# A change to a kernel

A Trainium2 kernel in raw Bass. Each change is traced through the code before it is run; then its result is given, and at the end why.

## The inputs

From the reference program:

~~~python
kernel_name = 'mk_flamingo_gated_d1_seqx_r4_5e74d6'
~~~

The reference program's inputs, by name, type and shape:

~~~text
x: float32 [4, 512, 512]
ctx_2048: float32 [4, 512, 512]
g_xattn: float32 [1]
g_ffn: float32 [1]
L0_xattn_w: float32 [512]
L0_xattn_u: float32 [512]
L0_ffn_ln1_w: float32 [512]
L0_ffn_ln2_w: float32 [512]
L0_ffn_Wq: float32 [512, 512]
L0_ffn_Wk: float32 [512, 512]
L0_ffn_Wv: float32 [512, 512]
L0_ffn_Wo: float32 [512, 512]
L0_ffn_A: float32 [512, 16]
L0_ffn_B: float32 [16, 2048]
L0_ffn_W_in_base: float32 [2048, 512]
L0_ffn_W_up_base: float32 [2048, 512]
L0_ffn_W_down: float32 [512, 2048]
~~~

## The kernel

This version passes the check below. Parts that the changes do not touch are left out, as marked.

~~~python
from contextlib import ExitStack
import numpy as np
import concourse.bass as bass
import concourse.mybir as mybir
F32, F32R, BF16 = mybir.dt.float32, mybir.dt.float32r, mybir.dt.bfloat16
ALU, ACT, AX = mybir.AluOpType, mybir.ActivationFunctionType, mybir.AxisListType
NB, T, D = 4, 512, 512
FF, R, H = 2048, 16, 16
HD = D // H
P = 128
TB, DB = T // P, D // P
NF = FF // P
G = H // 4
VW = 32
GA = H * R + R
LN_EPS, RMS_EPS = 1e-5, 1e-6
MASKED = -1e30
SM_SCALE = float(1.0 / np.sqrt(np.float32(HD)))
MOD_SCALE = 0.1
BONUS_LOW, SHIFT_LOW = -70.0, -40.0
DGE_SCRATCH = 1024
DVE_OWN_PER_BATCH = 46
E_AT = [0, 640, 1024, 512]
S_STEPS = [[(0, 3)], [(P, 2), (0, 0)], [(0, 1)]]
ST_STEPS = [[(0, 0)], [(P, 1), (0, 3)], [(0, 2)]]
ST_E = [(0, 512), (512, 512), (1024, 256)]
STEPS = 6 * G
LAG = 8
PROJ_AT = {1: -2, 2: 3, 3: 10}
ROUND_AT = {1: (0, 2), 2: (5, 7), 3: (13, 15)}
LOW_AT = {1: (1, 2, 3, 5, 6, 7, 9, 9), 2: (11, 12, 13, 15, 16, 17, 19, 20), 3: (28, 29, 30, 31, 32, 33, 34, 35)}
NORM_LAG = LAG + 9
BASE_AT = 4
TWO_PAIRS = 17
VALUE_BANK = [6, 7, 7, 6]
VALUE_AT = {2: 2, 3: 3}
HB = [6, 7, 4, 5]
H_ORDER = [2, 3, 0, 1]
st_bank = lambda m: 0 if m >= TWO_PAIRS and m % 2 else 2
KEYS_AT, SCANS_AT, RECIP_AT = [2, 3, 5, 6], [3, 4, 6, 7], [(3, 4), (5, 5), (6, 7), (8, 8)]
Y_AT, NORM2_AT = 9, 13
def flamingo_layer(nc, x, ctxT, w4, u4, gates, ln1, ln2, wqT, wkT, wv, wo, a4, b_mod, w_gu, w_down, out):
    es = ExitStack()
    with es:
        top = [nc.sbuf_base + (-nc.sbuf_base) % 64]
        def place(name, shape, dt, at=None):
            size = int(np.prod(shape[1:])) * (2 if dt == BF16 else 4)
            size += -size % 64
            off = top[0] if at is None else at[0]
            if at is None:
                top[0] += size
            else:
                at[0] += size
                assert at[0] <= at[1], name
            return nc.alloc_sbuf_tensor_at(name, shape, dt, offset=off)
        def region(size):
            at = top[0]
            top[0] += size
            return [at, at + size]
        def sem(name):
            return es.enter_context(nc.semaphore(name))
# ... lines 62 to 85 left out
        v_aug = place("v_aug", [P, TB, H, VW], F32)
        k_st = [place(f"k_st{i}", [P, 4, T], F32R) for i in range(3)]
        base_at = region(8192)
        raw_b = place("raw_b", [5 * R, FF], F32, list(base_at))
# ... lines 90 to 104 left out
        var_epsb = place("var_epsb", [P, TB], F32)
        rstdb = place("rstdb", [P, TB], F32)
        vr = place("vr", [P, TB], F32)
        ms_eps = place("ms_eps", [P, TB], F32)
        rms = place("rms", [P, TB], F32)
        hn_scale = place("hn_scale", [P, TB], F32)
        gr = place("gr", [P, TB], F32)
        base_mul = place("base_mul", [P, TB], F32)
        base_add = place("base_add", [P, TB], F32)
        mx = place("mx", [P, TB, 4], F32)
        nmc = place("nmc", [P, TB, 8], F32)
        nmrow = place("nmrow", [8, T], F32R)
        pvs = place("pvs", [P, T], F32)
        rl = place("rl", [P, TB, 4], F32)
        pvn = place("pvn", [P, TB, 4, R], F32)
        modp = place("modp", [P, G, TB, R], F32)
        modsum = place("modsum", [P, TB, R], F32)
        modt = place("modt", [P, TB, R], F32)
        h_a = place("h_a", [P, TB, R], F32)
        t_mod = place("t_mod", [P, TB, R], F32)
        tcols = place("tcols", [P, TB, 5 * R], F32)
        t_s = place("t_s", [5 * R, T], F32R)
        wide = region(24576 + 2 * 8192)
        e_at = [wide[0] + 16384, wide[1]]
        r2 = [wide[0], wide[0] + 24576]
# ... lines 130 to 141 left out
        r1a = list(r1)
        q_st = [place(f"q_st{i}", [P, 4, T], F32R, r1a) for i in range(3)]
        e_row = [place("e_row0", [P, 4, 1280], F32, r1a), place("e_row1", [P, 4, 1280], F32, e_at)]
        vT = place("vT", [P, DB, T], F32, r1)
        kexp = [place(f"kexp{i}", [P, T], F32, r1 if i < 2 else first_at) for i in range(4)]
        kv = [place(f"kv{i}", [P, T], F32, r1 if i < 2 else first_at) for i in range(4)]
        p_run = place("p_run", [P, T + 1], F32, r1)
        q_run = place("q_run", [P, T + 1], F32, r1)
# ... lines 150 to 158 left out
        ps = es.enter_context(nc.psum_tensor("ps", [P, 8, 512], F32))
        TPB = 7
        w_ld, woa_ld, b_ld = sem("w_ld"), sem("woa_ld"), sem("b_ld")
        small_ld, v_ld = sem("small_ld"), sem("v_ld")
        x_ld = [sem(f"x_ld{i}") for i in range(TB)]
        gu_ld = [sem(f"gu_ld{i}") for i in range(2)]
        d_ld = [sem(f"d_ld{i}") for i in range(2)]
        rep_ld = [sem(f"rep_ld{i}") for i in range(G)]
        nm_ld = [sem(f"nm_ld{i}") for i in range(G)]
        base_free = sem("base_free")
        const_rdy, prep_rdy, pool_own = sem("const_rdy"), sem("prep_rdy"), sem("pool_own")
        decay_rdy, ones_rdy = sem("decay_rdy"), sem("ones_rdy")
        woa_ps, ga_ps, woa_sb, wscaled, wsplit_hi, wsplit_lo, ga_hi, ga_lo = (sem(n) for n in (
            "woa_ps", "ga_ps", "woa_sb", "wscaled", "wsplit_hi", "wsplit_lo", "ga_hi", "ga_lo"))
        stats1, rstd1, xn_rdy, xnT_ps, kt_rdy, kexp_rdy, kv_rdy, recip_rdy, yT_rdy, yT_ps, x1_rdy = (sem(n) for n in (
            "stats1", "rstd1", "xn_rdy", "xnT_ps", "kt_rdy", "kexp_rdy", "kv_rdy", "recip_rdy", "yT_rdy", "yT_ps", "x1_rdy"))
        stats2, rstd2, ms2, rms2, hn_rdy, base_rdy, hnT_ps, hn_hi, hn_lo, h_hi, h_lo = (sem(n) for n in (
            "stats2", "rstd2", "ms2", "rms2", "hn_rdy", "base_rdy", "hnT_ps", "hn_hi", "hn_lo", "h_hi", "h_lo"))
        qk_ps, qk_hi, qk_lo, va_ps, va_sb, s_ps, smax_rdy, nmc_rdy, nm_ps, nmrow_rdy = (sem(n) for n in (
            "qk_ps", "qk_hi", "qk_lo", "va_ps", "va_sb", "s_ps", "smax_rdy", "nmc_rdy", "nm_ps", "nmrow_rdy"))
        st_ps, exp_rdy, pv_ps, pvs_rdy, pvT_ps, pvT_used, modsum_rdy, modt_rdy, t_rdy, tT_ps, tT_rdy = (sem(n) for n in (
            "st_ps", "exp_rdy", "pv_ps", "pvs_rdy", "pvT_ps", "pvT_used", "modsum_rdy", "modt_rdy", "t_rdy", "tT_ps", "tT_rdy"))
        gu_hi, gu_lo, wd_hi, wd_lo, gate_ps, up_ps, down_ps, th_rdy, gsil_rdy, prod_rdy, act_hi, act_lo, mlp_ps, fin_rdy = (sem(n) for n in (
            "gu_hi", "gu_lo", "wd_hi", "wd_lo", "gate_ps", "up_ps", "down_ps", "th_rdy", "gsil_rdy", "prod_rdy", "act_hi", "act_lo", "mlp_ps", "fin_rdy"))
        dve_own = sem("dve_own")
        f32 = lambda ap: ap.bitcast(F32)
        blk = lambda i: slice(i * P, (i + 1) * P)
        quad = lambda j: slice(32 * j, 32 * j + 32)
        k_of = lambda cb, first: kexp[cb if first else cb % 2][:]
        kv_of = lambda cb, first: kv[cb if first else cb % 2][:]
        block = es.enter_context(nc.Block())
        @block.sync
        def _(sp):
            def load_x(n):
                for tb in range(TB):
                    sp.dma_start(x_sb[:, tb, :], x[bass.ds(n, 1), blk(tb), :].rearrange("o p d -> (o p) d")).then_inc(x_ld[tb], 16)
            def load_v(n):
                sp.dma_start(vT[:], ctxT[bass.ds(n, 1), :, :].rearrange("o (cb p) t -> p (o cb) t", p=P)).then_inc(v_ld, 16)
            def load_gu(f):
                sp.dma_start(raw_gu[f % 2][:], w_gu[f]).then_inc(gu_ld[f % 2], 16)
            def load_d(f):
                sp.dma_start(raw_d[f % 2][:], w_down[blk(f), :]).then_inc(d_ld[f % 2], 16)
            load_x(0)
            for dst, src in ((w_sb, w4), (u_sb, u4), (gates_sb, gates), (ln1_sb, ln1), (ln2_sb, ln2)):
                sp.dma_start(dst[:], src).then_inc(small_ld, 16)
            load_v(0)
            sp.dma_start(raw_wo[:], wo.rearrange("(ot p) j -> p ot j", p=P)).then_inc(woa_ld, 16)
            sp.dma_start(a_sb[:], a4.rearrange("(ot p) r -> p ot r", p=P)).then_inc(woa_ld, 16)
            sp.dma_start(raw_wv[:], wv.rearrange("(jt p) d -> p jt d", p=P)).then_inc(woa_ld, 16)
            sp.dma_start(raw_wq[:], wqT.rearrange("(db p) j -> p db j", p=P)).then_inc(w_ld, 16)
            sp.dma_start(raw_wk[:], wkT.rearrange("(db p) j -> p db j", p=P)).then_inc(w_ld, 16)
            sp.wait_ge(const_rdy, 2)
            for row in (0, 2 * R, 4 * R):
                sp.dma_start(raw_b[row:row + R, :], b_mod).then_inc(b_ld, 16)
            for f in range(2):
                load_gu(f)
                load_d(f)
            def batch(b, last):
                def replicate(g):
                    sp.wait_ge(qk_hi, b * 8 * G + 8 * g + 4)
                    sp.dma_start(f32(q_st[g % 3][64:96, :, :]), f32(q_st[g % 3][0:32, :, :])).then_inc(rep_ld[g], 16)
                    sp.wait_ge(qk_hi, b * 8 * G + 8 * g + 8)
                    sp.dma_start(f32(k_st[g % 3][32:64, :, :]), f32(k_st[g % 3][0:32, :, :])).then_inc(rep_ld[g], 16)
                def maxima(g):
                    sp.wait_ge(nmrow_rdy, b * G + g + 1)
                    for c in range(2):
                        sp.dma_start(f32(q_st[g % 3][96 + c:97 + c, :, :]), f32(nmrow[4 * c:4 * c + 4, :])).then_inc(nm_ld[g], 16)
                replicate(0)
                replicate(1)
                maxima(0)
                replicate(2)
                maxima(1)
                replicate(3)
                maxima(2)
                maxima(3)
                if not last:
                    sp.wait_ge(pv_ps, (b + 1) * G)
                    load_x(b + 1)
                for f in (2, 3):
                    sp.wait_ge(gu_lo, b * NF + f - 1)
                    load_gu(f)
                sp.wait_ge(wd_lo, b * NF + 1)
                load_d(2)
                if not last:
                    load_v(b + 1)
                for f in range(NF):
                    if f + 4 < NF + 2 and not (last and f + 4 >= NF):
                        sp.wait_ge(gu_lo, b * NF + f + 3)
                        load_gu((f + 4) % NF)
                    if f + 3 < NF + 2 and not (last and f + 3 >= NF):
                        sp.wait_ge(wd_lo, b * NF + f + 2)
                        load_d((f + 3) % NF)
                for tb in range(TB):
                    sp.wait_ge(fin_rdy, b * TB + tb + 1)
                    sp.dma_start(out[bass.ds(b, 1), blk(tb), :].rearrange("o p d -> (o p) d"), base[:, tb, :]).then_inc(base_free, 16)
            with sp.Fori(0, NB - 1) as b:
                batch(b, False)
            batch(NB - 1, True)
            sp.wait_ge(base_free, 64 * (NB + 1))
        @block.gpsimd
        def _(pool):
# ... lines 260 to 280 left out
            def rstd_of_x(n):
                pool.wait_ge(stats1, n + 1)
                pool.tensor_tensor(rstd[:], var_eps[:], minus_half[:], ALU.pow).then_inc(rstd1, 1)
            def weigh_values(n, cb, first=False):
                if cb == 0:
                    pool.wait_ge(v_ld, 16 * (n + 1))
                pool.wait_ge(kexp_rdy, n * DB + cb + 1)
                pool.tensor_tensor(kv_of(cb, first), k_of(cb, first), vT[:, cb, :], ALU.mult).then_inc(kv_rdy, 1)
            def product(n, cb, first=False):
                pool.wait_ge(recip_rdy, n * DB + cb + 1)
                pool.tensor_tensor(yT[:, cb, :], kv_of(cb, first), k_of(cb, first), ALU.mult).then_inc(yT_rdy, 1)
            def scales_of_x1(n):
                pool.wait_ge(stats2, n + 1)
                pool.tensor_tensor(rstdb[:], var_epsb[:], minus_half[:], ALU.pow).then_inc(rstd2, 1)
                pool.wait_ge(ms2, n + 1)
                pool.tensor_tensor(rms[:], ms_eps[:], minus_half[:], ALU.pow).then_inc(rms2, 1)
            def low_gu(b, f):
                pool.wait_ge(gu_hi, b * NF + f + 1)
                pool.tensor_tensor(gu_s[f % 2][1][:], raw_gu[f % 2][:], f32(gu_s[f % 2][0][:]), ALU.subtract).then_inc(gu_lo, 1)
            def low_d(b, f):
                pool.wait_ge(wd_hi, b * NF + f + 1)
                pool.tensor_tensor(wd_s[f % 2][1][:], raw_d[f % 2][:], f32(wd_s[f % 2][0][:]), ALU.subtract).then_inc(wd_lo, 1)
            rstd_of_x(0)
            pool.wait_ge(rstd1, 1)
            for i in range(3):
                pool.memset(f32(k_st[i][96:98, :, :]), 1.0).then_inc(ones_rdy, 1)
            pool.wait_ge(ones_rdy, 3)
            for cb in range(DB):
                weigh_values(0, cb, True)
            def low_qk(i, db):
                raw, dst = ((raw_wq, wq_s), (raw_wk, wk_s))[i]
                pool.wait_ge(wsplit_hi, DB * i + db + 1)
                pool.tensor_tensor(dst[1][:, db, :], raw[:, db, :], f32(dst[0][:, db, :]), ALU.subtract).then_inc(wsplit_lo, 1)
            product(0, 0, True)
            product(0, 1, True)
# ... lines 316 to 325 left out
            pool.wait_ge(rms2, 1)
            pool.tensor_tensor(b_s[4 * R:5 * R, :], raw_b[4 * R:5 * R, :], f32(b_s[4 * R:5 * R, :]), ALU.subtract).then_inc(base_free, 64)
            pool.wait_ge(base_free, 64)
            def batch(b, last):
                low_gu(b, 0)
                low_gu(b, 1)
                low_d(b, 0)
                for f in range(NF):
                    if f + 2 < NF:
                        low_gu(b, f + 2)
                    if f + 1 < NF:
                        low_d(b, f + 1)
                    if not last:
                        if f == 0:
                            rstd_of_x(b + 1)
                        for cb in range(DB):
                            if f == KEYS_AT[cb]:
                                weigh_values(b + 1, cb)
                            if f == RECIP_AT[cb][1]:
                                product(b + 1, cb)
                        if f == NORM2_AT:
                            scales_of_x1(b + 1)
# ... lines 348 to 351 left out
        def _(act):
# ... lines 353 to 356 left out
            def kexp_step(n, cb, first=False):
                act.wait_ge(kt_rdy, n * DB + cb + 1)
                act.activation(k_of(cb, first), k_of(cb, first), ACT.Exp, bias=shift[:, cb:cb + 1]).then_inc(kexp_rdy, 1)
# ... lines 360 to 363 left out
            for j in range(4):
                op = act.activation(woa[quad(j), :, R * j:R * j + R], ps[quad(j), 0, 0:DB * R].rearrange("p (t r) -> p t r", r=R), ACT.Copy)
            op.then_inc(woa_sb, 1)
            act.wait_ge(w_ld, 32)
            for raw in (raw_wq, raw_wk):
                for db in range(DB):
                    act.activation(raw[:, db, :], raw[:, db, :], ACT.Copy, scale=ln1_sb[:, db:db + 1]).then_inc(wscaled, 1)
            for i, (raw, dst) in enumerate(((raw_wq, wq_s), (raw_wk, wk_s))):
                for db in range(DB):
                    act.wait_ge(wscaled, DB * i + db + 1)
                    act.activation(dst[0][:, db, :], raw[:, db, :], ACT.Copy).then_inc(wsplit_hi, 1)
            act.wait_ge(b_ld, 48)
            act.activation(b_s[:], raw_b[:], ACT.Copy).then_inc(wsplit_hi, 1)
            act.wait_ge(ga_ps, 1)
            for db in range(DB):
                act.activation(ga_s[0][:, db, 0:H * R], ps[:, 2 + db // 2, 256 * (db % 2):256 * (db % 2) + 256], ACT.Copy,
                               scale=ln1_sb[:, db:db + 1])
                act.activation(ga_s[0][:, db, H * R:GA], a_sb[:, db, :], ACT.Copy, scale=ln2_sb[:, db:db + 1]).then_inc(ga_hi, 1)
            def normed(n):
                for db in range(DB):
                    act.wait_ge(hnT_ps, n * DB + db + 1)
                    act.activation(hn_s[0][:, db, :], ps[:, HB[db], :], ACT.Copy).then_inc(hn_hi, 1)
                for db in H_ORDER:
                    act.wait_ge(hn_lo, n * DB + db + 1)
                    act.activation(h_s[0][:, db, :], ps[:, HB[db], :], ACT.Copy, scale=ln2_sb[:, db:db + 1]).then_inc(h_hi, 1)
            normed(0)
            def split_gu(b, f):
                act.wait_ge(gu_ld[f % 2], (b * NF + f - f % 2) * 8 + 16)
                if f >= 2:
                    act.wait_ge(up_ps, b * NF + f - 1)
                act.activation(gu_s[f % 2][0][:], raw_gu[f % 2][:], ACT.Copy).then_inc(gu_hi, 1)
            def split_d(b, f):
                act.wait_ge(d_ld[f % 2], (b * NF + f - f % 2) * 8 + 16)
                if f >= 2:
                    act.wait_ge(down_ps, b * (NF - 1) + f - 1)
                act.activation(wd_s[f % 2][0][:], raw_d[f % 2][:], ACT.Copy).then_inc(wd_hi, 1)
            def batch(b, last):
                def make_base():
                    act.wait_ge(base_free, 64 * (b + 1))
                    for tb in range(TB):
                        op = act.activation(base[:, tb, :], x_sb[:, tb, :], ACT.Identity, scale=base_mul[:, tb:tb + 1], bias=base_add[:, tb:tb + 1])
                    op.then_inc(base_rdy, 1)
                def minus_max_rows(g):
                    act.wait_ge(nm_ps, b * G + g + 1)
                    if g >= 1:
                        act.wait_ge(nm_ld[g - 1], 32 * (b + 1))
                    act.activation(nmrow[:], ps[0:8, TPB, :], ACT.Copy).then_inc(nmrow_rdy, 1)
                def qk_round(g, i):
                    act.wait_ge(qk_ps, b * 2 * G + 2 * g + i + 1)
                    if g >= 3 and i == 0:
                        act.wait_ge(st_ps, b * STEPS + 6 * (g - 2))
                    for j in range(4):
                        act.activation((q_st, k_st)[i][g % 3][0:32, j, :], ps[quad(j), 4 + i, :], ACT.Copy).then_inc(qk_hi, 1)
                def values(tb):
                    act.wait_ge(va_ps, b * TB + tb + 1)
                    bank = VALUE_BANK[tb]
                    act.activation(v_aug[:, tb, :, 0:R], ps[:, bank, 0:H * R].rearrange("p (h r) -> p h r", r=R), ACT.Copy)
                    act.activation(h_a[:, tb, :], ps[:, bank, H * R:GA], ACT.Copy).then_inc(va_sb, 1)
                def exps(m):
                    g, s, pr = m // 6, m % 6 // 2, m % 2
                    act.wait_ge(st_ps, b * STEPS + m + 1)
                    if m == 6:
                        act.wait_ge(base_rdy, b + 1)
                    if m % 6 == 0 and g >= 2:
                        act.wait_ge(pv_ps, b * G + g - 1)
                    at, width = ST_E[s]
                    act.activation(e_row[g % 2][:, 2 * pr:2 * pr + 2, at:at + width], ps[:, st_bank(m):st_bank(m) + 2, 0:width],
                                   ACT.Exp, scale=SM_SCALE).then_inc(exp_rdy, 1)
                def weighted(g):
                    act.wait_ge(pv_ps, b * G + g + 1)
                    if g >= 1:
                        act.wait_ge(pvT_ps, b * G + g)
                    act.activation(pvs[:], ps[:, 6, :], ACT.Copy).then_inc(pvs_rdy, 1)
                qk_round(0, 0)
                qk_round(0, 1)
                values(0)
                values(1)
                for n in range(STEPS + LAG):
                    if n == BASE_AT:
                        make_base()
                    if n % 6 == 0 and 6 <= n <= STEPS:
                        minus_max_rows(n // 6 - 1)
                    m = n - LAG
                    if m >= 0:
                        exps(m)
                    for g, at in ROUND_AT.items():
                        for i in range(2):
                            if n == at[i]:
                                qk_round(g, i)
                    for tb, at in VALUE_AT.items():
                        if n == at + 1:
                            values(tb)
                    if m >= 6 and m % 6 == 0:
                        weighted(m // 6 - 1)
                    if n in (STEPS - 4, STEPS - 2):
                        split_gu(b, (n - STEPS + 4) // 2)
                weighted(G - 1)
                split_d(b, 0)
                act.wait_ge(modsum_rdy, b + 1)
                act.activation(modt[:], modsum[:], ACT.Tanh).then_inc(modt_rdy, 1)
                for f in range(NF):
# ... lines 465 to 467 left out
                    if f >= 2:
                        act.wait_ge(down_ps, b * (NF - 1) + f - 1)
                    act.activation(act_s[f % 2][0][:], prod[:], ACT.Copy).then_inc(act_hi, 1)
                    if f + 2 < NF:
                        split_gu(b, f + 2)
                    if f + 1 < NF:
                        split_d(b, f + 1)
                    if not last and f in KEYS_AT:
                        kexp_step(b + 1, KEYS_AT.index(f))
                if not last:
                    normed(b + 1)
# ... lines 479 to 482 left out
        def _(dve):
            own = {"base": 0, "n": 0}
            def mine(op):
                own["n"] += 1
                op.then_inc(dve_own, 1)
            def settled():
                dve.wait_ge(dve_own, own["base"] + own["n"])
            def moments(stats, mean, var):
                settled()
                mine(dve.tensor_tensor(half_diff[:], stats[:, :, 1], stats[:, :, 4], ALU.subtract))
                mine(dve.tensor_tensor(mean[:], stats[:, :, 1], stats[:, :, 4], ALU.add))
                mine(dve.tensor_tensor(var[:], stats[:, :, 2], stats[:, :, 5], ALU.add))
                settled()
                mine(dve.scalar_tensor_tensor(half_diff[:], half_diff[:], 0.25, half_diff[:], ALU.mult, ALU.mult))
                mine(dve.tensor_scalar(mean[:], mean[:], 0.5, None, ALU.mult))
                settled()
                mine(dve.scalar_tensor_tensor(var[:], var[:], 1.0 / D, half_diff[:], ALU.mult, ALU.add))
                settled()
            def norm1(n, first):
                for tb in range(TB):
                    dve.wait_ge(x_ld[tb], 16 * (n + 1))
                    op = dve.bn_stats(bn6[:, tb, :], x_sb[:, tb, :])
                mine(op)
                moments(bn6, mean, var)
                dve.tensor_scalar(var_eps[:], var[:], LN_EPS, None, ALU.add).then_inc(stats1, 1)
            def norm1_apply(n, first):
                dve.wait_ge(rstd1, n + 1)
                if not first:
                    dve.wait_ge(hnT_ps, n * DB)
                for tb in range(TB):
                    op = dve.tensor_scalar(norm[:, tb, :], x_sb[:, tb, :], mean[:, tb:tb + 1], rstd[:, tb:tb + 1],
                                           ALU.subtract, ALU.mult)
                op.then_inc(xn_rdy, 1)
            def keys(n, cb, first, bank=TPB):
                dve.wait_ge(xnT_ps, n * DB + cb + 1)
                if cb == 0 and not first:
                    dve.wait_ge(pv_ps, n * G)
                if cb >= 2 and not first:
                    dve.wait_ge(yT_rdy, n * DB + cb - 1)
                dve.scalar_tensor_tensor(k_of(cb, first), steps[:], neg_wp[:, cb:cb + 1], ps[:, bank, :],
                                         ALU.mult, ALU.add).then_inc(kt_rdy, 1)
            def scans(n, cb, first=False):
                if cb == 0:
                    dve.memset(p_run[:, 0:1], 0.0)
                    dve.memset(q_run[:, 0:1], 0.0)
                a = decay[:, cb:cb + 1].broadcast_to([P, T])
                dve.wait_ge(kv_rdy, n * DB + cb + 1)
                k, kv_ = k_of(cb, first), kv_of(cb, first)
                dve.tensor_tensor_scan(q_run[:, 1:T + 1], a, k, 0.0, ALU.mult, ALU.add)
                mine(dve.tensor_tensor_scan(p_run[:, 1:T + 1], a, kv_, 0.0, ALU.mult, ALU.add))
                settled()
                dve.scalar_tensor_tensor(k, q_run[:, 0:T], rho[:, cb:cb + 1], k, ALU.mult, ALU.add)
                mine(dve.scalar_tensor_tensor(kv_, p_run[:, 0:T], rho[:, cb:cb + 1], kv_, ALU.mult, ALU.add))
            def recips(n, cb, half=None, first=False):
                settled()
                at = slice(0, T) if half is None else slice(half * T // 2, (half + 1) * T // 2)
                op = dve.reciprocal(k_of(cb, first)[:, at], k_of(cb, first)[:, at])
                if half == 0:
                    mine(op)
                else:
                    op.then_inc(recip_rdy, 1)
            def residual1(n, tb, bank=TPB):
                dve.wait_ge(yT_ps, n * TB + tb + 1)
                dve.scalar_tensor_tensor(x_sb[:, tb, :], ps[:, bank, :], gate_t[:, 0:1], x_sb[:, tb, :],
                                         ALU.mult, ALU.add).then_inc(x1_rdy, 1)
                dve.wait_ge(x1_rdy, n * TB + tb + 1)
                mine(dve.bn_stats(bn6b[:, tb, :], x_sb[:, tb, :]))
            def norm2(n):
# ... lines 551 to 566 left out
                for tb in range(TB):
                    op = dve.tensor_scalar(norm[:, tb, :], x_sb[:, tb, :], meanb[:, tb:tb + 1], hn_scale[:, tb:tb + 1],
                                           ALU.subtract, ALU.mult)
                op.then_inc(hn_rdy, 1)
            norm1(0, True)
# ... lines 572 to 574 left out
            settled()
            mine(dve.tensor_tensor(bonus[:], u_sb[:], neg_wp[:], ALU.subtract))
            settled()
            mine(dve.tensor_scalar(bonus[:], bonus[:], BONUS_LOW, None, ALU.max))
# ... lines 579 to 590 left out
            for db in range(DB):
                dve.scalar_tensor_tensor(ga_s[1][:, db, 0:H * R], ps[:, 2 + db // 2, 256 * (db % 2):256 * (db % 2) + 256],
                                         ln1_sb[:, db:db + 1], f32(ga_s[0][:, db, 0:H * R]), ALU.mult, ALU.subtract)
                dve.scalar_tensor_tensor(ga_s[1][:, db, H * R:GA], a_sb[:, db, :], ln2_sb[:, db:db + 1],
                                         f32(ga_s[0][:, db, H * R:GA]), ALU.mult, ALU.subtract).then_inc(ga_lo, 1)
            for tb in range(TB):
                residual1(0, tb, 4 + tb)
            norm2(0)
            own_prologue = own["n"]
            def normed(n):
                for db in range(DB):
                    dve.wait_ge(hn_hi, n * DB + db + 1)
                    dve.tensor_tensor(hn_s[1][:, db, :], ps[:, HB[db], :], f32(hn_s[0][:, db, :]), ALU.subtract).then_inc(hn_lo, 1)
                for i, db in enumerate(H_ORDER):
                    dve.wait_ge(h_hi, n * DB + i + 1)
                    dve.scalar_tensor_tensor(h_s[1][:, db, :], ps[:, HB[db], :], ln2_sb[:, db:db + 1], f32(h_s[0][:, db, :]),
                                             ALU.mult, ALU.subtract).then_inc(h_lo, 1)
            def finish(b):
                for tb in range(TB):
                    dve.wait_ge(mlp_ps, b * TB + tb + 1)
                    dve.scalar_tensor_tensor(base[:, tb, :], ps[:, tb, :], half_gate[:], base[:, tb, :],
                                             ALU.mult, ALU.add).then_inc(fin_rdy, 1)
            normed(0)
            def batch(b, last):
                own["base"], own["n"] = own_prologue + b * DVE_OWN_PER_BATCH, 0
                def qk_low(g, i, heads=range(4)):
                    st, at = ((q_st, 32), (k_st, 64))[i]
                    for j in heads:
                        dve.wait_ge(qk_hi, b * 8 * G + 8 * g + 4 * i + j + 1)
                        op = dve.tensor_tensor(st[g % 3][at:at + 32, j, :], ps[quad(j), 4 + i, :], f32(st[g % 3][0:32, j, :]), ALU.subtract)
                    if 3 in heads:
                        op.then_inc(qk_lo, 1)
                def maxima(n):
                    g, s, pr = n // 6, n % 6 // 2, n % 2
                    if n % 6 == 0 and g >= 1:
                        dve.wait_ge(nmc_rdy, b * G + g)
                    for i in range(2):
                        j = 2 * pr + i
                        dve.wait_ge(s_ps, 2 * (b * STEPS + n) + i + 1)
                        for at, qb in S_STEPS[s]:
                            op = dve.reduce_max(mx[:, qb, j:j + 1], ps[:, i, at:at + (qb + 1) * P], AX.X)
                        op.then_inc(smax_rdy, 1)
                        for lg, at in LOW_AT.items():
                            for c in range(8):
                                if at[c] == 2 * n + i:
                                    qk_low(lg, c // 4, (c % 4,))
                def minus_max(g):
                    dve.wait_ge(smax_rdy, 2 * (b * STEPS + 6 * g + 6))
                    if g >= 1:
                        dve.wait_ge(nm_ps, b * G + g)
                    mine(dve.tensor_scalar(nmc[:, :, 0:4].bitcast(F32R), mx[:], -1.0, None, ALU.mult))
                    settled()
                    dve.scalar_tensor_tensor(nmc[:, :, 4:8], mx[:], -1.0, nmc[:, :, 0:4], ALU.mult, ALU.subtract).then_inc(nmc_rdy, 1)
                def weighted(g):
                    dve.wait_ge(pvT_ps, b * G + g + 1)
                    pvT = ps[:, TPB, :].rearrange("p (q j c) -> p q j c", q=TB, j=4)
                    mine(dve.reciprocal(rl[:], pvT[:, :, :, R]))
                    settled()
                    for qb in range(TB):
                        op = dve.tensor_tensor(pvn[:, qb, :, :], pvT[:, qb, :, 0:R], rl[:, qb, :].unsqueeze(2).broadcast_to([P, 4, R]), ALU.mult)
                    op.then_inc(pvT_used, 1)
                    dve.wait_ge(pvT_used, b * G + g + 1)
                    mine(dve.reduce_sum(modp[:, g, :, :], pvn[:].rearrange("p q j r -> p q r j"), AX.X))
                qk_low(0, 0)
                qk_low(0, 1)
                for n in range(STEPS + LAG):
                    if n < STEPS:
                        maxima(n)
                    if n % 6 == 5 and n < STEPS:
                        minus_max(n // 6)
                    if n >= NORM_LAG and (n - NORM_LAG) % 6 == 0:
                        weighted((n - NORM_LAG) // 6)
                weighted(G - 1)
                settled()
                dve.reduce_sum(modsum[:], modp[:].rearrange("p g q r -> p q r g"), AX.X).then_inc(modsum_rdy, 1)
                dve.wait_ge(modt_rdy, b + 1)
                mine(dve.scalar_tensor_tensor(t_mod[:], modt[:], MOD_SCALE, h_a[:], ALU.mult, ALU.mult))
                settled()
                dve.tensor_copy(tcols[:, :, 0:R].bitcast(F32R), t_mod[:])
                mine(dve.tensor_copy(tcols[:, :, 4 * R:5 * R].bitcast(F32R), t_mod[:]))
                settled()
                dve.tensor_tensor(tcols[:, :, 2 * R:3 * R], t_mod[:], tcols[:, :, 0:R], ALU.subtract).then_inc(t_rdy, 1)
                dve.wait_ge(tT_ps, b + 1)
                dve.tensor_copy(t_s[:], ps[0:5 * R, TPB, :]).then_inc(tT_rdy, 1)
                for f in range(NF):
# ... lines 676 to 684 left out
                    dve.wait_ge(act_hi, b * NF + f + 1)
                    dve.tensor_tensor(act_s[f % 2][1][:], prod[:], f32(act_s[f % 2][0][:]), ALU.subtract).then_inc(act_lo, 1)
                    if not last:
                        n = b + 1
# ... lines 689 to 692 left out
                        for cb in range(DB):
                            if f == RECIP_AT[cb][1] and RECIP_AT[cb][0] < f:
                                recips(n, cb, 1)
                        for cb in range(DB):
# ... lines 697 to 700 left out
                        for cb in range(DB):
                            if f == RECIP_AT[cb][0]:
                                recips(n, cb, 0 if RECIP_AT[cb][1] > f else None)
                        if f in KEYS_AT and f not in SCANS_AT:
                            keys(n, KEYS_AT.index(f), False)
                        if Y_AT <= f < Y_AT + TB:
                            residual1(n, f - Y_AT)
# ... lines 708 to 717 left out
        def _(pe):
            def split_matmul(dst, w_hi, w_lo, m_hi, m_lo, start, stop):
                pe.matmul(dst, w_hi, m_hi, start=start, stop=False)
                pe.matmul(dst, w_hi, m_lo, start=False, stop=False)
                return pe.matmul(dst, w_lo, m_hi, start=False, stop=stop)
            def keys_T(n, cb, bank=TPB, shared=True):
                pe.wait_ge(xn_rdy, n + 1)
                if cb >= 1 and shared:
                    pe.wait_ge(kt_rdy, n * DB + cb)
                for tb in range(TB):
                    op = pe.transpose(ps[:, bank, blk(tb)], norm[:, tb, blk(cb)], ident[:])
                op.then_inc(xnT_ps, 1)
            def rows_y(n, tb, bank=TPB, shared=True):
                pe.wait_ge(yT_rdy, (n + 1) * DB)
                if tb >= 1 and shared:
                    pe.wait_ge(x1_rdy, n * TB + tb)
                for cb in range(DB):
                    op = pe.transpose(ps[:, bank, blk(cb)], yT[:, cb, blk(tb)], ident[:])
                op.then_inc(yT_ps, 1)
            def normed_T(n, db):
                pe.wait_ge(hn_rdy, n + 1)
                for tb in range(TB):
                    op = pe.transpose(ps[:, HB[db], blk(tb)], norm[:, tb, blk(db)], ident[:])
                op.then_inc(hnT_ps, 1)
# ... lines 742 to 758 left out
            for db in range(DB):
                normed_T(0, db)
            pe.wait_ge(wsplit_lo, 2 * DB)
            pe.wait_ge(ones_rdy, 3)
            pe.wait_ge(const_rdy, 8)
            def batch(b, last):
                def project(g, i, dbs=range(DB)):
                    w = (wq_s, wk_s)[i]
                    if g == 0:
                        pe.wait_ge(h_lo, b * DB + i + 1)
                    elif 0 in dbs:
                        pe.wait_ge(qk_lo, b * 2 * G + 2 * (g - 1) + i + 1)
                    for db in dbs:
                        op = split_matmul(ps[:, 4 + i, :], w[0][:, db, blk(g)], w[1][:, db, blk(g)], hn_s[0][:, db, :], hn_s[1][:, db, :],
                                          db == 0, db == DB - 1)
                    if DB - 1 in dbs:
                        op.then_inc(qk_ps, 1)
                def values(tb):
                    if tb < 2:
                        pe.wait_ge(h_lo, b * DB + 2 + tb + 1)
                    else:
                        pe.wait_ge(va_sb, b * TB + 2)
                    for db in range(DB):
                        op = split_matmul(ps[:, VALUE_BANK[tb], 0:GA], hn_s[0][:, db, blk(tb)], hn_s[1][:, db, blk(tb)],
                                          ga_s[0][:, db, :], ga_s[1][:, db, :], db == 0, db == DB - 1)
                    op.then_inc(va_ps, 1)
                def scores(n):
                    g, s, pr = n // 6, n % 6 // 2, n % 2
                    if n % 6 == 0:
                        pe.wait_ge(rep_ld[g], 32 * (b + 1))
                        pe.wait_ge(qk_lo, b * 2 * G + 2 * g + 2)
                    for i in range(2):
                        j = 2 * pr + i
                        if n >= 1:
                            pe.wait_ge(smax_rdy, 2 * (b * STEPS + n) + i - 1)
                        for at, qb in S_STEPS[s]:
                            w = (qb + 1) * P
                            pe.matmul(ps[:, i, at:at + w], q_st[g % 3][0:96, j, blk(qb)], k_st[g % 3][0:96, j, 0:w], start=True, stop=False)
                            op = pe.matmul(ps[:, i, at + w - P:at + w], identb[:], mask_qk[:], start=False, stop=True)
                        op.then_inc(s_ps, 1)
                def scores_T(m):
                    g, s, pr = m // 6, m % 6 // 2, m % 2
                    if m % 6 == 0:
                        pe.wait_ge(nm_ld[g], 32 * (b + 1))
                    if m == TWO_PAIRS:
                        pe.wait_ge(smax_rdy, 2 * (b + 1) * STEPS)
                    elif m >= 1:
                        pe.wait_ge(exp_rdy, b * STEPS + (m if m < TWO_PAIRS else m - 1))
                    for at, kb in ST_STEPS[s]:
                        w = T - kb * P
                        for i in range(2):
                            pe.matmul(ps[:, st_bank(m) + i, at:at + w], k_st[g % 3][0:98, 2 * pr + i, blk(kb)],
                                      q_st[g % 3][0:98, 2 * pr + i, kb * P:T], start=True, stop=False)
                        for i in range(2):
                            op = pe.matmul(ps[:, st_bank(m) + i, at:at + P], identb[:], mask_kq[:], start=False, stop=True)
                    op.then_inc(st_ps, 1)
                def maxima_T(g):
                    pe.wait_ge(nmc_rdy, b * G + g + 1)
                    if g == 0:
                        pe.wait_ge(va_sb, b * TB + 3)
                    else:
                        pe.wait_ge(nmrow_rdy, b * G + g)
                    if g >= 2:
                        pe.wait_ge(pvT_used, b * G + g - 1)
                    for qb in range(TB):
                        op = pe.transpose(ps[0:8, TPB, blk(qb)], nmc[:, qb, :], ident[:])
                    op.then_inc(nm_ps, 1)
                def weigh(g):
                    pe.wait_ge(exp_rdy, b * STEPS + 6 * g + 6)
                    if g == 0:
                        pe.wait_ge(va_sb, (b + 1) * TB)
                    else:
                        pe.wait_ge(pvs_rdy, b * G + g)
                    for kb in range(TB):
                        w = T - kb * P
                        for j in range(4):
                            op = pe.matmul(ps[quad(j), 6, kb * P:T], v_aug[:, kb, 4 * g + j, :], e_row[g % 2][:, j, E_AT[kb]:E_AT[kb] + w],
                                           start=kb == 0, stop=kb == TB - 1)
                    op.then_inc(pv_ps, 1)
                def weighed_T(g):
                    pe.wait_ge(pvs_rdy, b * G + g + 1)
                    pe.wait_ge(nmrow_rdy, b * G + min(g + 2, G))
                    if g == G - 1:
                        pe.wait_ge(pvT_used, b * G + g)
                    for qb in range(TB):
                        op = pe.transpose(ps[:, TPB, blk(qb)], pvs[:, blk(qb)], ident[:])
                    op.then_inc(pvT_ps, 1)
                def gate(f, dbs=range(DB)):
                    if 0 in dbs:
                        if f == 0:
                            pe.wait_ge(qk_lo, (b + 1) * 2 * G)
                        elif f >= 2:
                            pe.wait_ge(prod_rdy, b * NF + f - 1)
                        pe.wait_ge(gu_lo, b * NF + f + 1)
                    for db in dbs:
                        split_matmul(ps[:, 4 + (2 * f) % 3, :], gu_s[f % 2][0][:, blk(db)], gu_s[f % 2][1][:, blk(db)],
                                     h_s[0][:, db, :], h_s[1][:, db, :], db == 0, False)
                def gate_mod(f):
                    if f == 0:
                        pe.wait_ge(base_free, 64)
                        pe.wait_ge(tT_rdy, b + 1)
                    pe.matmul(ps[:, 4 + (2 * f) % 3, :], b_s[:, blk(f)], t_s[:], start=False, stop=True).then_inc(gate_ps, 1)
                def up(f, dbs=range(DB)):
                    if f >= 1:
                        pe.wait_ge(gsil_rdy, b * NF + f)
                    for db in dbs:
                        op = split_matmul(ps[:, 4 + (2 * f + 1) % 3, :], gu_s[f % 2][0][:, D + db * P:D + (db + 1) * P],
                                          gu_s[f % 2][1][:, D + db * P:D + (db + 1) * P],
                                          h_s[0][:, db, :], h_s[1][:, db, :], db == 0, db == DB - 1)
                    if DB - 1 in dbs:
                        op.then_inc(up_ps, 1)
                def down(f):
                    pe.wait_ge(act_lo, b * NF + f + 1)
                    pe.wait_ge(wd_lo, b * NF + f + 1)
                    for tb in range(TB):
                        op = split_matmul(ps[:, tb, :], act_s[f % 2][0][:, blk(tb)], act_s[f % 2][1][:, blk(tb)],
                                          wd_s[f % 2][0][:], wd_s[f % 2][1][:], f == 0, f == NF - 1)
                        if f == NF - 1:
                            op.then_inc(mlp_ps, 1)
                    if f < NF - 1:
                        op.then_inc(down_ps, 1)
# ... lines 880 to 884 left out
                values(1)
                for n in range(min(PROJ_AT.values()), STEPS + LAG):
                    if 0 <= n < STEPS:
                        scores(n)
                    if n % 6 == 0 and 6 <= n <= STEPS:
                        maxima_T(n // 6 - 1)
                    for g, at in PROJ_AT.items():
                        if at <= n < at + 4:
                            project(g, (n - at) // 2, ((0, 1), (2, 3))[(n - at) % 2])
                    for tb, at in VALUE_AT.items():
                        if n == at:
                            values(tb)
                    m = n - LAG
                    if m == STEPS - 6:
                        gate(0)
                    if m >= 0:
# ... lines 901 to 943 left out
def kernel(x, ctx_2048, g_xattn, g_ffn, L0_xattn_w, L0_xattn_u, L0_ffn_ln1_w, L0_ffn_ln2_w, L0_ffn_Wq, L0_ffn_Wk,
# ... lines 945 to 963 left out
    args = [nc.dram_tensor(k, v.shape, F32, kind="ExternalInput").ap() for k, v in arrays.items()]
    args.append(nc.dram_tensor("out_dram", (NB, T, D), F32, kind="ExternalOutput").ap())
# ... lines 966 to 968 left out
~~~

## The check

Each version is built for the chip and then run in the instruction-level simulator with its race detector on. The run must end, and the outputs must be finite and agree with the reference within bounds. A version can fail by a data race, a semaphore race, a deadlock, NaN or inf, wrong values, a read of memory that it has not written, or a refusal by the build. The simulator fills memory that was never written with NaN and refuses most reads of bytes that still belong to an earlier tile. The race detector takes semaphore waits and drains, with what follows from them, as order. Queue order serves between TensorE's matmuls and transposes, except in the row-tile case below; on another engine it does not order a compute instruction's write after an earlier compute instruction's read, whatever the distance. It also counts as data races, when nothing orders them, two engines on one PSUM bank and 32-partition quadrant, reads included; two matmuls from different row tiles of one tiling mode into one bank and quadrant; and two Pool instructions in which different Q7 cores both read or both write the same 16 partitions, the cores being counted from each operand's start partition. A wait on an engine's compute instruction covers its earlier compute instructions. Most reads of SBUF or PSUM bytes last written under another tensor's name are refused, padding included.

## Change 1, to the kernel above

~~~diff
--- before.py
+++ after.py
@@ -27,8 +27,9 @@
 STEPS = 6 * G
 LAG = 8
 PROJ_AT = {1: -2, 2: 3, 3: 10}
+STAGE_AT = {1: (0, 2), 2: (5, 7), 3: (12, 14)}
 ROUND_AT = {1: (0, 2), 2: (5, 7), 3: (13, 15)}
-LOW_AT = {1: (1, 2, 3, 5, 6, 7, 9, 9), 2: (11, 12, 13, 15, 16, 17, 19, 20), 3: (28, 29, 30, 31, 32, 33, 34, 35)}
+LOW_AT = {1: (1, 3), 2: (6, 8), 3: (12, 14)}
 NORM_LAG = LAG + 9
 BASE_AT = 4
 TWO_PAIRS = 17
@@ -114,6 +115,8 @@
         mx = place("mx", [P, TB, 4], F32)
         nmc = place("nmc", [P, TB, 8], F32)
         nmrow = place("nmrow", [8, T], F32R)
+        qk_hi4 = place("qk_hi4", [P, T], F32R)
+        qk_lo4 = [place(f"{n}_lo4", [P, T], F32R) for n in "qk"]
         pvs = place("pvs", [P, T], F32)
         rl = place("rl", [P, TB, 4], F32)
         pvn = place("pvn", [P, TB, 4, R], F32)
@@ -174,8 +177,8 @@
             "stats1", "rstd1", "xn_rdy", "xnT_ps", "kt_rdy", "kexp_rdy", "kv_rdy", "recip_rdy", "yT_rdy", "yT_ps", "x1_rdy"))
         stats2, rstd2, ms2, rms2, hn_rdy, base_rdy, hnT_ps, hn_hi, hn_lo, h_hi, h_lo = (sem(n) for n in (
             "stats2", "rstd2", "ms2", "rms2", "hn_rdy", "base_rdy", "hnT_ps", "hn_hi", "hn_lo", "h_hi", "h_lo"))
-        qk_ps, qk_hi, qk_lo, va_ps, va_sb, s_ps, smax_rdy, nmc_rdy, nm_ps, nmrow_rdy = (sem(n) for n in (
-            "qk_ps", "qk_hi", "qk_lo", "va_ps", "va_sb", "s_ps", "smax_rdy", "nmc_rdy", "nm_ps", "nmrow_rdy"))
+        qk_ps, qk_stage, qk_hi, qk_lo, va_ps, va_sb, s_ps, smax_rdy, nmc_rdy, nm_ps, nmrow_rdy = (sem(n) for n in (
+            "qk_ps", "qk_stage", "qk_hi", "qk_lo", "va_ps", "va_sb", "s_ps", "smax_rdy", "nmc_rdy", "nm_ps", "nmrow_rdy"))
         st_ps, exp_rdy, pv_ps, pvs_rdy, pvT_ps, pvT_used, modsum_rdy, modt_rdy, t_rdy, tT_ps, tT_rdy = (sem(n) for n in (
             "st_ps", "exp_rdy", "pv_ps", "pvs_rdy", "pvT_ps", "pvT_used", "modsum_rdy", "modt_rdy", "t_rdy", "tT_ps", "tT_rdy"))
         gu_hi, gu_lo, wd_hi, wd_lo, gate_ps, up_ps, down_ps, th_rdy, gsil_rdy, prod_rdy, act_hi, act_lo, mlp_ps, fin_rdy = (sem(n) for n in (
@@ -214,21 +217,26 @@
                 load_gu(f)
                 load_d(f)
             def batch(b, last):
-                def replicate(g):
-                    sp.wait_ge(qk_hi, b * 8 * G + 8 * g + 4)
-                    sp.dma_start(f32(q_st[g % 3][64:96, :, :]), f32(q_st[g % 3][0:32, :, :])).then_inc(rep_ld[g], 16)
-                    sp.wait_ge(qk_hi, b * 8 * G + 8 * g + 8)
-                    sp.dma_start(f32(k_st[g % 3][32:64, :, :]), f32(k_st[g % 3][0:32, :, :])).then_inc(rep_ld[g], 16)
+                def stack(g):
+                    for i, (st, low, second) in enumerate(((q_st, 32, 64), (k_st, 64, 32))):
+                        if g >= 1:
+                            sp.wait_ge(qk_lo, b * 2 * G + 2 * g + i + 1)
+                            if g >= 3:
+                                sp.wait_ge(st_ps, b * STEPS + 6 * (g - 2))
+                            for j in range(4):
+                                sp.dma_start(f32(st[g % 3][low:low + 32, j, :]), f32(qk_lo4[i][quad(j), :])).then_inc(rep_ld[g], 16)
+                        sp.wait_ge(qk_hi, b * 8 * G + 8 * g + 4 * i + 4)
+                        sp.dma_start(f32(st[g % 3][second:second + 32, :, :]), f32(st[g % 3][0:32, :, :])).then_inc(rep_ld[g], 16)
                 def maxima(g):
                     sp.wait_ge(nmrow_rdy, b * G + g + 1)
                     for c in range(2):
                         sp.dma_start(f32(q_st[g % 3][96 + c:97 + c, :, :]), f32(nmrow[4 * c:4 * c + 4, :])).then_inc(nm_ld[g], 16)
-                replicate(0)
-                replicate(1)
+                stack(0)
+                stack(1)
                 maxima(0)
-                replicate(2)
+                stack(2)
                 maxima(1)
-                replicate(3)
+                stack(3)
                 maxima(2)
                 maxima(3)
                 if not last:
@@ -408,12 +416,21 @@
                     if g >= 1:
                         act.wait_ge(nm_ld[g - 1], 32 * (b + 1))
                     act.activation(nmrow[:], ps[0:8, TPB, :], ACT.Copy).then_inc(nmrow_rdy, 1)
+                def qk_stage_hi(g, i):
+                    act.wait_ge(qk_ps, b * 2 * G + 2 * g + i + 1)
+                    act.wait_ge(qk_lo, b * 2 * G + 2 * g + i)
+                    act.wait_ge(qk_hi, b * 8 * G + 8 * g + 4 * i)
+                    act.activation(qk_hi4[:], ps[:, 4 + i, :], ACT.Copy).then_inc(qk_stage, 1)
                 def qk_round(g, i):
-                    act.wait_ge(qk_ps, b * 2 * G + 2 * g + i + 1)
-                    if g >= 3 and i == 0:
+                    if g == 0:
+                        act.wait_ge(qk_ps, b * 2 * G + i + 1)
+                    else:
+                        act.wait_ge(qk_stage, b * 2 * (G - 1) + 2 * (g - 1) + i + 1)
+                    if g >= 3:
                         act.wait_ge(st_ps, b * STEPS + 6 * (g - 2))
                     for j in range(4):
-                        act.activation((q_st, k_st)[i][g % 3][0:32, j, :], ps[quad(j), 4 + i, :], ACT.Copy).then_inc(qk_hi, 1)
+                        act.activation((q_st, k_st)[i][g % 3][0:32, j, :], ps[quad(j), 4 + i, :] if g == 0 else f32(qk_hi4[quad(j), :]),
+                                       ACT.Copy).then_inc(qk_hi, 1)
                 def values(tb):
                     act.wait_ge(va_ps, b * TB + tb + 1)
                     bank = VALUE_BANK[tb]
@@ -446,6 +463,9 @@
                     m = n - LAG
                     if m >= 0:
                         exps(m)
+                    for g, at in STAGE_AT.items():
+                        if n in at:
+                            qk_stage_hi(g, at.index(n))
                     for g, at in ROUND_AT.items():
                         for i in range(2):
                             if n == at[i]:
@@ -613,13 +633,17 @@
             normed(0)
             def batch(b, last):
                 own["base"], own["n"] = own_prologue + b * DVE_OWN_PER_BATCH, 0
-                def qk_low(g, i, heads=range(4)):
+                def qk_low(i):
                     st, at = ((q_st, 32), (k_st, 64))[i]
-                    for j in heads:
-                        dve.wait_ge(qk_hi, b * 8 * G + 8 * g + 4 * i + j + 1)
-                        op = dve.tensor_tensor(st[g % 3][at:at + 32, j, :], ps[quad(j), 4 + i, :], f32(st[g % 3][0:32, j, :]), ALU.subtract)
-                    if 3 in heads:
-                        op.then_inc(qk_lo, 1)
+                    for j in range(4):
+                        dve.wait_ge(qk_hi, b * 8 * G + 4 * i + j + 1)
+                        op = dve.tensor_tensor(st[0][at:at + 32, j, :], ps[quad(j), 4 + i, :], f32(st[0][0:32, j, :]), ALU.subtract)
+                    op.then_inc(qk_lo, 1)
+                def qk_low4(g, i):
+                    dve.wait_ge(qk_stage, b * 2 * (G - 1) + 2 * (g - 1) + i + 1)
+                    if g >= 2:
+                        dve.wait_ge(rep_ld[g - 1], 160 * (b + 1))
+                    dve.tensor_tensor(qk_lo4[i][:], ps[:, 4 + i, :], f32(qk_hi4[:]), ALU.subtract).then_inc(qk_lo, 1)
                 def maxima(n):
                     g, s, pr = n // 6, n % 6 // 2, n % 2
                     if n % 6 == 0 and g >= 1:
@@ -630,10 +654,6 @@
                         for at, qb in S_STEPS[s]:
                             op = dve.reduce_max(mx[:, qb, j:j + 1], ps[:, i, at:at + (qb + 1) * P], AX.X)
                         op.then_inc(smax_rdy, 1)
-                        for lg, at in LOW_AT.items():
-                            for c in range(8):
-                                if at[c] == 2 * n + i:
-                                    qk_low(lg, c // 4, (c % 4,))
                 def minus_max(g):
                     dve.wait_ge(smax_rdy, 2 * (b * STEPS + 6 * g + 6))
                     if g >= 1:
@@ -651,13 +671,16 @@
                     op.then_inc(pvT_used, 1)
                     dve.wait_ge(pvT_used, b * G + g + 1)
                     mine(dve.reduce_sum(modp[:, g, :, :], pvn[:].rearrange("p q j r -> p q r j"), AX.X))
-                qk_low(0, 0)
-                qk_low(0, 1)
+                qk_low(0)
+                qk_low(1)
                 for n in range(STEPS + LAG):
                     if n < STEPS:
                         maxima(n)
                     if n % 6 == 5 and n < STEPS:
                         minus_max(n // 6)
+                    for g, at in LOW_AT.items():
+                        if n in at:
+                            qk_low4(g, at.index(n))
                     if n >= NORM_LAG and (n - NORM_LAG) % 6 == 0:
                         weighted((n - NORM_LAG) // 6)
                 weighted(G - 1)
@@ -785,7 +808,7 @@
                 def scores(n):
                     g, s, pr = n // 6, n % 6 // 2, n % 2
                     if n % 6 == 0:
-                        pe.wait_ge(rep_ld[g], 32 * (b + 1))
+                        pe.wait_ge(rep_ld[g], (32 if g == 0 else 160) * (b + 1))
                         pe.wait_ge(qk_lo, b * 2 * G + 2 * g + 2)
                     for i in range(2):
                         j = 2 * pr + i
~~~

### Trace

1. The diff, hunk by hunk.
 - Constants: `STAGE_AT` is new; `LOW_AT` becomes two places per group, now compared with n.
 - SBUF: `qk_hi4` and two `qk_lo4` tiles, [P, 512] F32R, 2048 bytes per partition each.
 - Semaphores: `qk_stage` is new.
 - SP: `replicate` becomes `stack`; for g >= 1 it adds four DMAs per operand from `qk_lo4` and a `st_ps` wait at g = 3.
 - ACT: `qk_stage_hi` copies bank 4+i to `qk_hi4`; `qk_round` reads it for g >= 1.
 - DVE: `qk_low` serves g = 0 only; `qk_low4` does one 128-partition subtract.
 - PE: `scores` waits for `rep_ld[g]` at 160 per batch for g >= 1.

2. Semaphore totals per batch. `qk_stage`: 3 groups × 2 = 6, matching `b * 2 * (G - 1)`. `qk_lo`: 2 from `qk_low` and 6 from `qk_low4`, giving 8 = 2G. `qk_hi`: still 4 per round, 32 in all. `rep_ld[0]`: two DMAs, 32. `rep_ld[1..3]`: (4 + 1) × 2 × 16 = 160. Every wait on `rep_ld` asks for the full total, so no partial count is trusted; the Trainium skill's DMA page says only the full increment means that all data landed. Next-batch increments come after `qk_lo` of that batch, which follows the earlier waits. The new DVE operation avoids `mine`, so 46 stays correct.

3. Can `qk_hi4` be overwritten too early? Its readers are DVE `qk_low4` and the ACT round. The stage waits `qk_lo >= 2g + i` and `qk_hi >= 8g + 4i`. For (1,1): 3 and 12, hence low4(1,0) and round(1,0). For (3,1): 7 and 28, hence low4(3,0) and round(3,0). For (1,0) in the next batch, both bases cover all of the old batch. The round waits `qk_stage`, closing the same-engine read after write. In ACT order, stage/round are n=0/0, 2/2, 5/5, 7/7, 12/13, 14/15, so each round reads its own stage.

4. Can `qk_lo4[i]` be overwritten while a DMA reads it? For g = 2 and 3, `dve.wait_ge(rep_ld[g - 1], 160 * (b + 1))` covers it. For g = 1 there is no direct wait. The old reader is stack(3) of batch b-1. PE `scores(18)` waited on `rep_ld[3]` in full, `s_ps` followed, and DVE `maxima(18)` waited on that before the next batch. This closes the chain.

5. Stack destinations. q gets high at 0:32, low at 32:64, high at 64:96; k gets high, high, low. The products are hi·hi, lo·hi, hi·lo, as before. Each low DMA is [32, 512] from `qk_lo4[i][quad(j), :]` to `[low:low+32, j, :]`, and head j lives in quadrant j. At g = 3 slot 0 is reused: `st_ps >= 6` means scores_T(0..5), and on the PE queue scores(0..5) before them, are finished. ACT takes that wait for both i. Slots 1 and 2 were last read in batch b-1; ACT's exps waited for all `st_ps` there, then stage, then `qk_lo`, then SP. DVE's g = 0 low rows overwrite DMA-written rows of old g = 3: the chain is `rep_ld[3]`, PE, `s_ps`, DVE. Slot 0 rows 0:32 were read by stack(0)'s copy before round(3); PE waited on `rep_ld[0]` before the `st_ps` that ACT waits on.

6. PSUM banks 4 and 5. PE writes, ACT stages, and DVE subtracts after `qk_stage`. The next `project(g, i)` waits `qk_lo >= 2(g-1)+i+1`, which is the DVE read of the same bank, itself after the ACT read. The round no longer touches PSUM for g >= 1, so a late round(3,0) cannot meet PE. `gate(0)` at bank 4 waits for all 8 `qk_lo`. No two engines use one bank and quadrant unordered.

7. Is there a cycle in the first trips? ACT stage(1,0) at n=0 needs `qk_ps >= 3` (PE n=-2,-1), `qk_lo >= 2` and `qk_hi >= 8`. DVE low4(1,0) follows maxima(1). PE project(2,0) at n=3 needs `qk_lo >= 3`: met. ACT stage(1,1) at n=2 needs `qk_ps >= 4` (PE n=1) and 3. DVE low4(1,1) is at n=3; PE project(2,1) at n=5 needs 4. PE scores(6) needs `rep_ld[1] >= 160`; stack(1) stands before `maxima(0)` on SP and needs only `qk_lo` 3, 4 and `qk_hi` 12, 16. All come earlier.

8. Middle trips. Stage(2,0), ACT n=5: `qk_ps >= 5` from PE n=4. Low4(2,0), DVE n=6: needs scores(6) and `rep_ld[1]`. Stage(2,1), ACT n=7: `qk_ps >= 6` from PE n=6 and `qk_lo >= 5` from DVE n=6. ACT n=6 waits `nm_ps`, from PE n=6, which needs DVE n=5 and values(2). Low4(2,1), DVE n=8. SP maxima(0) needs `nmrow_rdy` from ACT n=6, then stack(2) gets 5, 6 and 24. PE scores(12) waits for that.

9. Last group. Could low4(3,0) at DVE n=12 hold PE? It needs stage(3,0) at ACT n=12, after minus_max_rows(1) and exps(4). These need PE n=12 maxima_T(1) and scores_T(4); PE n=12 needs DVE n=11 and `rep_ld[2]`. No return arc. Stage(3,1) at ACT n=14 stands after exps(6), needing scores_T(6) at PE n=14, after scores(14), which needs `smax_rdy` 27 and 28 from DVE n=13, and `nm_ld[1]` from SP maxima(1), which precedes stack(3). It also needs `qk_ps >= 8`, from PE n=13. DVE low4(3,1) at n=14 then proceeds. Stack(3) needs 7, `st_ps` 6, 28, 8, 32, the last from ACT n=15; scores(18) comes later. `weighted(0)` on ACT stands after stage(3,1) at n=14; PE's call of `weigh` is among left-out lines, but DVE has already passed its n=13 work and ACT waited similarly there before. Round(3,1) at n=15 kept its place.

10. Legality and values. DVE reads one PSUM and one SBUF tensor, both at partition 0. ACT reads from quadrant starts and writes at 0, as it already did from PSUM. Copying rounded F32R values again leaves them unchanged. The DMAs move bytes under F32 views of both sides, without a cast. Every new tile is wholly written before its first read.

11. Space grows by 6144 bytes per partition. Large parts of the layout are left out (before `v_aug`, after `raw_b`, after `r2`), so no total can be formed. The aliased regions and `DGE_SCRATCH = 1024` suggest a tight budget; this remains the open risk.

12. Weighing. No printed line yields a race, cycle, stale read or wrong product. The riskiest new access is the DMA read of `qk_lo4` against the next subtract, closed by `dve.wait_ge(rep_ld[g - 1], 160 * (b + 1))`, and across batches by the wait in scores(18). The version is expected to pass; a build refusal for space is the main alternative.

Verdict before the run: it passes the check (chance of passing: 77 in 100).

### Result

The version passed the check.

## Why change 1 passed

A near version failed with a data race:

~~~text
PsumBankConflict: PSUM bank conflict (core 0): DVE READ(ps) and the earlier Activation READ(ps) both use PSUM bank 4, partitions 0-31, and nothing orders them: the earlier instruction is Activation instruction #58 and engine DVE is only synchronized with Activation instructions through #57.
Prior Instruction I-973 : ACT Activation wait:S[qk_ps]>=R[Activation_tmp_967] out=[dt.float32r@q_st1_138_set:[[2048, 32], [1, 512]]] in=[dt.float32@ps_set+2048:[[4096, 32], [1, 512]], 0, 1, 0] func=ActivationFunctionType.Copy  update:S[qk_hi]++1
[cut]
~~~

From that version to this one:

~~~diff
--- before.py
+++ after.py
@@ -420,11 +420,16 @@
                     act.wait_ge(qk_ps, b * 2 * G + 2 * g + i + 1)
                     act.wait_ge(qk_lo, b * 2 * G + 2 * g + i)
+                    act.wait_ge(qk_hi, b * 8 * G + 8 * g + 4 * i)
                     act.activation(qk_hi4[:], ps[:, 4 + i, :], ACT.Copy).then_inc(qk_stage, 1)
                 def qk_round(g, i):
-                    act.wait_ge(qk_ps, b * 2 * G + 2 * g + i + 1)
-                    if g >= 3 and i == 0:
+                    if g == 0:
+                        act.wait_ge(qk_ps, b * 2 * G + i + 1)
+                    else:
+                        act.wait_ge(qk_stage, b * 2 * (G - 1) + 2 * (g - 1) + i + 1)
+                    if g >= 3:
                         act.wait_ge(st_ps, b * STEPS + 6 * (g - 2))
                     for j in range(4):
-                        act.activation((q_st, k_st)[i][g % 3][0:32, j, :], ps[quad(j), 4 + i, :], ACT.Copy).then_inc(qk_hi, 1)
+                        act.activation((q_st, k_st)[i][g % 3][0:32, j, :], ps[quad(j), 4 + i, :] if g == 0 else f32(qk_hi4[quad(j), :]),
+                                       ACT.Copy).then_inc(qk_hi, 1)
                 def values(tb):
                     act.wait_ge(va_ps, b * TB + tb + 1)
@@ -787,5 +792,4 @@
                     elif 0 in dbs:
                         pe.wait_ge(qk_lo, b * 2 * G + 2 * (g - 1) + i + 1)
-                        pe.wait_ge(qk_hi, b * 8 * G + 8 * (g - 1) + 4 * i + 4)
                     for db in dbs:
                         op = split_matmul(ps[:, 4 + i, :], w[0][:, db, blk(g)], w[1][:, db, blk(g)], hn_s[0][:, db, :], hn_s[1][:, db, :],
@@ -866,5 +870,5 @@
                     if 0 in dbs:
                         if f == 0:
-                            pe.wait_ge(qk_hi, (b + 1) * 8 * G)
+                            pe.wait_ge(qk_lo, (b + 1) * 2 * G)
                         elif f >= 2:
                             pe.wait_ge(prod_rdy, b * NF + f - 1)
~~~

The fragile place is bank 4 or 5 for groups 1 to 3, where ACT's heads and the new 128-partition DVE subtract both want the projection. The deciding rule is the check's: two engines on one PSUM bank and quadrant need order, reads included. The Trainium skill's PSUM page says the same of the chip: ScalarE-read with VectorE-read collides.

Here ACT reads the bank once, in `act.activation(qk_hi4[:], ps[:, 4 + i, :], ACT.Copy).then_inc(qk_stage, 1)`. DVE waits on `qk_stage` before `qk_low4`. The rounds then read `f32(qk_hi4[quad(j), :])`, so no later ACT read of that bank is left. PE refills it only after `qk_lo`, which follows DVE's read and, through `qk_stage`, ACT's.

The near version kept `ps[quad(j), 4 + i, :]` in every round. Its message names ACT instruction #58, writing `q_st1_138_set` from `ps_set+2048`, 32 partitions: group 1, head 0, bank 4. DVE was synchronized only through #57, likely the stage copy. The round thus read the bank beside DVE's subtract. The new operand removes that read. The new source needs its own guards: the round waits on `qk_stage`, and `act.wait_ge(qk_hi, b * 8 * G + 8 * g + 4 * i)` keeps the next stage from overwriting `qk_hi4` before the round has read it.

The trace in hindsight. The forecast was right. Step 6 decided it: the round for g >= 1 no longer touches PSUM, and DVE's read follows the single stage read. Step 3 closed the reuse of `qk_hi4`.

Step 2 is false in "Next-batch increments come after `qk_lo` of that batch": `stack(0)` has no `qk_lo` wait and increments `rep_ld[0]` after `qk_hi` alone.

Step 9 rested partly on a guess about the left-out call of `weigh`. The pass settles that no deadlock occurs there, and also step 11's open doubt: the 6144 added bytes per partition fit.

To carry over. When one wide read on a second engine replaces per-head reads of a PSUM bank, check that every read of that bank by the first engine, not only the one that signals, is ordered with it. If a staging tile takes over those reads, check its reuse against all its readers.
